# A change to a kernel

A Trainium2 kernel in raw Bass. Each change is traced through the code before it is run; then its result is given, and at the end why.

## The inputs

From the reference program:

~~~python
kernel_name = 'mk_decoder_postln_d1_seqx_r8_5a9664'
~~~

The reference program's inputs, by name, type and shape:

~~~text
x: float32 [64, 64, 128]
ctx_1024: float32 [64, 64, 128]
L0_attn_mask: bool [4, 256]
L0_attn_W_qk: float32 [128, 1024]
L0_attn_W_v: float32 [128, 128]
L0_attn_W_out: float32 [128, 128]
L0_attn_b_out: float32 [128]
L0_attn_conv: float32 [8, 21]
L0_xattn_w_igate: float32 [4, 384]
L0_xattn_b_igate: float32 [4]
L0_xattn_w_fgate: float32 [4, 384]
L0_xattn_b_fgate: float32 [4]
L0_xattn_ln_weight: float32 [128]
L0_ffn_shared_up: float32 [1, 128, 512]
L0_ffn_shared_down: float32 [1, 512, 128]
L0_ffn_routed_up: float32 [8, 128, 512]
L0_ffn_routed_down: float32 [8, 512, 128]
L0_ffn_router_w: float32 [128, 8]
~~~

## The kernel

This version passes the check below. Parts that the changes do not touch are left out, as marked.

~~~python
import concourse.bass as bass
from concourse import mybir
from contextlib import ExitStack
F32 = mybir.dt.float32
F32R = mybir.dt.float32r
BF16 = mybir.dt.bfloat16
I32 = mybir.dt.int32
ALU = mybir.AluOpType
ACT = mybir.ActivationFunctionType
AX = mybir.AxisListType
P = 128
B, S, D = 64, 64, 128
NT = B * S // P
GT = 4
NG = NT // GT
W = GT * P
H, DQ = 8, 64
DV = D // H
MAXPOS = 10
NH, DH = 4, 32
FF, E = 512, 8
FC = FF // P
FILL_TILES = 2 * NT + E
SLOT_TILES = FILL_TILES - 1
EARLY = 24
IN_LOOP = 56
LATE = SLOT_TILES - EARLY
ROW = D + 2
GATE, DEST = D, D + 1
DUMP = 9
REG = B * S + P
NR = NG // 2
RT = 2 * GT
BIG = 1e30
LN_EPS = 1e-5
N_CONST, N_TABLES = 20, 27
class Steps:
    def __init__(self, eng, sem):
        self.eng, self.sem, self.base, self.n = eng, sem, 0, 0
    def __call__(self, ins):
        self.n += 1
        ins.then_inc(self.sem, 1)
        self.eng.wait_ge(self.sem, self.base + self.n)
    def start(self, base):
        self.base, self.n = base, 0
def pause(eng, sem, value, passed):
    eng.wait_ge(sem, value)
    eng.sem_inc(passed, 1)
def spread(ap, shape):
    return ap.unsqueeze(len(shape) - 1).broadcast_to(shape)
def decoder_layer(nc, x, ctx_in, w_qk, w_v, w_out, b_out, conv, w_ig, b_ig, w_fg, b_fg, ln_w,
                  sh_up, sh_down, ro_up, ro_down, router_w, out):
    es = ExitStack()
    def sb(name, shape, dt=F32):
        return es.enter_context(nc.sbuf_tensor(name, shape, dt))
    def sem(name):
        return es.enter_context(nc.semaphore(name))
    pair = es.enter_context(nc.psum_tensor("pair", [P, 2, 512], F32))
    bank = [pair[:, n, :] for n in range(2)]
    bank += [es.enter_context(nc.psum_tensor(f"bank{n}", [P, 512], F32)) for n in range(2, 8)]
    x_tok = x.rearrange("(t a) s d -> (a s) t d", a=2)
    ctx_tok = ctx_in.rearrange("(t a) s d -> (a s) t d", a=2)
    out_tok = out.rearrange("(t a) s d -> (a s) t d", a=2)
    conv_pad = nc.dram_tensor("conv_pad", (H, P), F32, kind="Internal").ap()
    slots = nc.dram_tensor("slots", (E * REG + FILL_TILES * P, ROW), F32, kind="Internal").ap()
    routed = nc.dram_tensor("routed", (2 * B * S + DUMP * P, D), F32, kind="Internal").ap()
    tkr = sb("tkr", [P, NT, ROW])
    tok = tkr[:, :, 0:D]
    x2T = sb("x2T", [P, NT * P])
    wup = sb("wup", [P, E * FF])
    wdn = sb("wdn", [P, E * FC * D])
    sup = sb("sup", [P, FF])
    sdn = sb("sdn", [P, FC, D])
    ident = sb("ident", [P, P])
    identb = sb("identb", [P, P], BF16)
# ... lines 76 to 91 left out
    HR = P // GT
# ... lines 93 to 98 left out
    xT = sb("xT", [P, W])
    zbuf = sb("zbuf", [P, max(H * W, NT * ROW)])
    z = [a[:, 0:H * W].rearrange("p (h w) -> p h w", h=H) for a in (zbuf, wup)]
    tk1 = zbuf[:, 0:NT * ROW].rearrange("p (t r) -> p t r", r=ROW)
    prob = sb("prob", [P, GT, H * S])
    wqk = prob[:, 0:2, :].rearrange("p a b -> p (a b)")
# ... lines 105 to 151 left out
    hrs = sb("hrs", [P, GT * NH])
    mvf = sb("mvf", [P, NT, 2])
    lnf = sb("lnf", [P, NT])
    rstdf = sb("rstdf", [P, NT])
    shift = sb("shift", [P, NT])
    lg = sb("lg", [P, RT, E])
    m8 = sb("m8", [P, RT])
# ... lines 159 to 163 left out
    io_e = sb("io_e", [P, E])
    io_128 = sb("io_128", [1, NT])
    io_full = sb("io_full", [1, NT])
    io_tau = sb("io_tau", [1, LATE])
    io_reg = sb("io_reg", [1, E])
# ... lines 169 to 174 left out
    slotf = sb("slotf", [P, 2, RT])
    slot = sb("slot", [P, 2, NT], I32)
    one8 = sb("one8", [1, E])
    cnt = sb("cnt", [1, E])
    padi = sb("padi", [1, E], I32)
    gt = sb("gt", [1, E, NT])
    ntile = sb("ntile", [1, E])
    ctile = sb("ctile", [1, E])
# ... lines 183 to 189 left out
    texp = sb("texp", [1, LATE])
    texpi = sb("texpi", [1, SLOT_TILES], I32)
    toff = sb("toff", [1, LATE])
    toffi = sb("toffi", [1, SLOT_TILES], I32)
    prefill = x2T[:, 0:DUMP * ROW].rearrange("p (b r) -> p b r", r=ROW)
    shT = [qblk[a][:, :, :, :].rearrange("p n h s -> p (n h s)").rearrange("p (c w) -> p c w", w=W) for a in range(2)]
    NX = 8
# ... lines 197 to 207 left out
    res_ok stat_ok mv_ok lnv_ok rstd_ok x1_ok asteps cs_ok x1T_ps x1T_ok cT_ps cT_ok g_ps
    vc_ps nrm_ok nsq_ok fabs_ok fexp_ok flog_ok igsteps al_ok rh_ok mrow_ok emx_ok floor_ok qblk_ok
    vals_ok dd_ps decay_ok c_ok u_ps h_ok hsq_ok hva_ok hn_ok hln_ok hrs_ok res1_ok mv1_ok lnv1_ok
    rstd1_ok x2_ok bsteps x2T_ps lg_ps lg_ok lmax_ok lexp_ok tokb_ok lnd_ok fl_ps hlw_ok
    tk_ok x2e_ok shift_ok rsteps hotb_ok rank_ps rk_ok slot_ok cnt_ok toff_ok st_pad iota_ok
    pre_ok shu_ps sh_ok shd_ps shk_ps base_ok xr_ps xrT_ok up_ps wst_ok hT_ok y_ps y_ok passed_pool
    passed_dve passed_act passed_pe mv2_ok lnv2_ok rstd2_ok fina_ok find_ok tot_ps st_fin st_out""".split()
    s = {n: sem(n) for n in names}
# ... lines 216 to 219 left out
    def g4(t):
        return bass.ds(t, GT)
    SH_BANK = [0, 1, 7, 3]
    FIN_BANK = [4, 5, 0, 1, 2, 3, 6, 7]
    A_TILES = [(3, g + 1) for g in range(NG - 3)] + [(4, NG - 2), (0, NG - 2), (4, NG - 1)]
    D_TILES = [(1, g + 1) for g in range(NG - 3)] + [(0, NG - 3), (4, NG - 2), (0, NG - 2)]
    def total(t):
        g, k = t // GT, t % GT
        return bank[FIN_BANK[g]][:, k * D:(k + 1) * D]
    def x_bank(g):
        return bank[4 if g == 0 else 0]
    def c_bank(g):
        return bank[5 if g == 0 else 1]
    block = es.enter_context(nc.Block())
    @block.sync
    def _(sp):
        def load_x(g):
            r = slice(g * GT, g * GT + GT)
            if g > 1:
                sp.wait_ge(s["ld_tok"], 16 * (g - 1))
            sp.dma_start(tok[:, r, :], x_tok[:, r, :]).then_inc(s["ld_tok1" if g == 1 else "ld_tok"], 16)
        sp.dma_start(cin[:, :], conv).then_inc(s["ld_conv"], 16)
        load_x(0)
# ... lines 243 to 262 left out
        sp.dma_start(sdn[:, :, :], sh_down[0].rearrange("(c p) h -> p c h", p=P)).then_inc(s["ld_sh"], 16)
        sp.dma_start(wdn[:, :].rearrange("p (e c h) -> p e c h", e=E, c=FC),
                     ro_down.rearrange("e (c p) h -> p e c h", p=P)).then_inc(s["ld_wdn"], 16)
        def context(g):
            if g > 0:
                sp.wait_ge(s["cT_ps"], g)
            sp.dma_start(cs[:, :, :], ctx_tok[:, g * GT:g * GT + GT, :]).then_inc(s["cs_ok"], 16)
        def second_copy(g):
            r = slice(g * GT, g * GT + GT)
            sp.wait_ge(s["x2_ok"], GT * g + GT)
            if g > 0:
                sp.wait_ge(s["tk_ok"], 16 * g)
            sp.dma_start(tk1[:, r, 0:D], tok[:, r, :]).then_inc(s["tk_ok"], 16)
# ... lines 276 to 283 left out
        def load_slots(t, n):
            row = sp.value_load(toffi[0:1, bass.ds(t, 1)], min_val=0, max_val=E * REG + (SLOT_TILES - 1) * P)
            sp.dma_start(xr[n][:, :], slots[bass.ds(row, P), :]).then_inc(ld_xr[n], 16)
        def slot_loop(lo, hi):
            with sp.Fori(lo, hi) as i:
                for n in range(NX):
                    sp.wait_ge(sc_y[n % 4], 16 * (2 * i - 1 + n // 4))
                    load_slots(i * NX + n, n)
# ... lines 292 to 297 left out
        for e in range(E):
            row = sp.value_load(padi[0:1, e:e + 1], min_val=0, max_val=E * REG - P)
            sp.dma_start(slots[bass.ds(row, P), :], slots[E * REG + e * P:E * REG + e * P + P, :]).then_inc(s["st_pad"], 16)
        slot_loop(1, EARLY // NX)
        sp.wait_ge(s["toff_ok"], 2)
        sp.wait_ge(s["st_pad"], 16 * E)
        for b in range(NR // 2, NR):
            sp.wait_ge(scat[b], 16 * 2 * RT)
        slot_loop(EARLY // NX, SLOT_TILES // NX)
        for n in range(SLOT_TILES % NX):
            sp.wait_ge(sc_y[n % 4], 16 * (2 * (SLOT_TILES // NX) - 1 + n // 4))
            load_slots(SLOT_TILES - SLOT_TILES % NX + n, n)
        for n in range(4):
            sp.wait_ge(sc_y[n], 16 * len(range(n, SLOT_TILES, 4)))
        for g in range(NG):
            r = slice(g * GT, g * GT + GT)
            if g >= 2:
                sp.wait_ge(ld_y[max(g - 3, 0)], 32)
            for k, y in enumerate((y0, y1)):
                sp.dma_start(y[:, r, :], routed[k * B * S:(k + 1) * B * S, :].rearrange("(p t) d -> p t d", t=NT)[:, r, :])\
                    .then_inc(ld_y[g], 16)
        for g in range(NG):
# ... lines 320 to 325 left out
    def _(pool):
        st = Steps(pool, s["const_p"])
        def x_lo(g, q):
            pool.wait_ge(s["xhi_ok"], g + 1)
            pool.wait_ge(s["z_ps"], H * g)
            pool.wait_ge(s["xT_ok"], g + 1)
            pool.tensor_tensor(xT_lo[:, :], xTp[q][:, :], xT_hi[:, :], ALU.subtract).then_inc(s["xlo_ok"], 1)
        def bias_in(g):
            r = g4(g * GT) if not isinstance(g, int) else slice(g * GT, g * GT + GT)
            pool.wait_ge(s["ld_attn"], 16 * 3)
            pool.wait_ge(s["xT_ps"], g + 1)
            pool.tensor_tensor(tok[:, r, :], tok[:, r, :], bout[:, :].unsqueeze(1).broadcast_to([P, GT, D]), ALU.add)\
                .then_inc(s["tokb_ok"], 1)
# ... lines 339 to 349 left out
                                  pattern=[[0, NH], [1, S]], channel_multiplier=-1))
        st(pool.memset(trib[:, :], 1.0))
        st(pool.affine_select(out=trib[:, :], in_=trib[:, :], compare_op=ALU.is_gt, fill=0.0, base=0,
                              pattern=[[1, P]], channel_multiplier=-1))
        st(pool.memset(cen[:, :], -1.0 / DH))
        for h in range(NH):
            v = cen[:, h * DH:(h + 1) * DH]
            st(pool.affine_select(out=v, in_=v, compare_op=ALU.is_ge, fill=0.0, base=-h * DH, pattern=[[0, DH]], channel_multiplier=1))
            st(pool.affine_select(out=v, in_=v, compare_op=ALU.is_ge, fill=0.0, base=(h + 1) * DH - 1, pattern=[[0, DH]], channel_multiplier=-1))
        st(pool.tensor_tensor(cen[:, :], cen[:, :], ident[:, :], ALU.add))
        st(pool.iota(io_e[:, :], [[-1, E]], base=E, channel_multiplier=0, allow_small_or_imprecise_dtypes=True))
        st(pool.iota(io_128[:, :], [[P, NT]], base=0, channel_multiplier=0, allow_small_or_imprecise_dtypes=True))
        st(pool.iota(io_reg[:, :], [[REG, E]], base=0, channel_multiplier=0, allow_small_or_imprecise_dtypes=True))
        st(pool.iota(io_full[:, :], [[P, NT]], base=P - 1, channel_multiplier=0, allow_small_or_imprecise_dtypes=True))
        st(pool.iota(io_tau[:, :], [[1, LATE]], base=0, channel_multiplier=0, allow_small_or_imprecise_dtypes=True))
        st(pool.iota(ext[:, :, 0], [[REG, E]], base=0, channel_multiplier=0, allow_small_or_imprecise_dtypes=True))
        st(pool.iota(tkr[:, :, :].bitcast(I32)[:, :, DEST], [[1, NT]], base=0, channel_multiplier=NT))
        bias_in(0)
        x_lo(1, 1)
        bias_in(1)
        st(pool.memset(prefill[:, :, :], 0.0))
        pool.iota(prefill[:, :, :].bitcast(I32)[:, :, DEST], [[P, DUMP]], base=2 * B * S,
                  channel_multiplier=1).then_inc(s["pre_ok"], 1)
        for q in range(2):
            pool.memset(qblk[q][:, :, :, :], 0.0).then_inc(s["qzero_ok"], 1)
        with pool.Fori(1, NG // 2) as i:
            for n in range(2):
                bias_in(2 * i + n)
                x_lo(2 * i + n, n)
        def weighted(g):
            pool.wait_ge(s["h_ok"], 2 * g + 2)
            if g > 0:
                pool.wait_ge(s["res1_ok"], g)
            pool.tensor_tensor(hlw[:, :, :].rearrange("p (k h) d -> p k (h d)", k=GT),
                               hst[g % 2][:, :, :].rearrange("p (k h) d -> p k (h d)", k=GT),
                               lnw[:, :].unsqueeze(1).broadcast_to([P, GT, D]), ALU.mult).then_inc(s["hlw_ok"], 1)
        def scatter(n):
            t, k = n // 2, n % 2
            g = t // GT
            if n % (2 * GT) == 0:
                pool.wait_ge(s["slot_ok"], g // 2 + 1)
                pool.wait_ge(s["tk_ok"], 16 * (g + 1))
            pool.indirect_dma_start(slots, bass.IndirectOffsetOnAxis(ap=slot[:, k, t:t + 1], axis=0),
                                    (tkr, tk1)[k][:, t, :], None).then_inc(scat[g // 2], 16)
        def in_group(g):
            first = 2 * GT * (g - 5)
            pool.wait_ge(s["dd_ps"], GT * g + 1)
            scatter(first)
            pool.wait_ge(s["dd_ps"], GT * g + 2)
            scatter(first + 1)
            pool.wait_ge(s["dd_ps"], GT * g + 3)
            scatter(first + 2)
            pool.wait_ge(s["u_ps"], GT * g + 1)
            scatter(first + 3)
            pool.wait_ge(s["dd_ps"], GT * g + 4)
            scatter(first + 4)
            pool.wait_ge(s["u_ps"], GT * g + 2)
            scatter(first + 5)
            pool.wait_ge(s["lg_ps"], g - 1)
            scatter(first + 6)
            pool.wait_ge(s["u_ps"], GT * g + 4)
            scatter(first + 7)
        def in_shared(g):
            first = 2 * GT * 3 + 2 + 4 * (g - 1)
            pool.wait_ge(s["shu_ps"], FC * g + 2)
            scatter(first)
            pool.wait_ge(s["shu_ps"], FC * g + FC)
            scatter(first + 1)
            pool.wait_ge(s["shk_ps"], 3 * (g - 1) + 2)
            scatter(first + 2)
            pool.wait_ge(s["shd_ps"], g)
            scatter(first + 3)
        pool.wait_ge(s["s_ps"], NT)
        pool.iota(tk1[:, :, :].bitcast(I32)[:, :, DEST], [[1, NT]], base=B * S, channel_multiplier=NT).then_inc(s["iota_ok"], 1)
        pool.wait_ge(s["iota_ok"], 1)
        for g in range(1, NG + 1):
            weighted(g - 1)
            if 5 <= g < NG:
                in_group(g)
        pool.wait_ge(s["x2T_ps"], NG - 1)
        scatter(2 * GT * 3)
        pool.wait_ge(s["lg_ps"], NG - 1)
        scatter(2 * GT * 3 + 1)
        for g in range(1, NG):
            in_shared(g)
        pool.wait_ge(s["shk_ps"], 3 * (NG - 1) + 2)
        scatter(IN_LOOP - 2)
        pool.wait_ge(s["shd_ps"], NG)
        scatter(IN_LOOP - 1)
        def rows_out(t, n):
            pause(pool, s["y_ok"], t + 1, s["passed_pool"])
            pool.indirect_dma_start(routed, bass.IndirectOffsetOnAxis(ap=xr[n][:, :].bitcast(I32)[:, DEST:DEST + 1], axis=0),
                                    yr[n % 4][:, :], None).then_inc(sc_y[n % 4], 16)
        for t in range(2 * NX):
            rows_out(t, t % NX)
            if t % 2 == 0 and IN_LOOP + t // 2 < 2 * NT:
                scatter(IN_LOOP + t // 2)
        with pool.Fori(2, SLOT_TILES // NX) as i:
            for n in range(NX):
                rows_out(NX * i + n, n)
        for n in range(SLOT_TILES % NX):
            rows_out(SLOT_TILES - SLOT_TILES % NX + n, n)
    @block.scalar
    def _(act):
        def x_hi(g, q):
            act.wait_ge(s["xT_ok"], g + 1)
            act.wait_ge(s["z_ps"], H * g)
            act.activation(xT_hi[:, :], xTp[q][:, :], ACT.Copy).then_inc(s["xhi_ok"], 1)
        def x_evac(g, q):
            act.wait_ge(s["xT_ps"], g + 1)
            act.activation(xTp[q][:, :], bank[7][:, :], ACT.Copy).then_inc(s["xT_ok"], 1)
        def z_evac(g, h, q):
            act.wait_ge(s["z_ps"], H * g + h + 1)
            act.activation(z[q][:, h, :], bank[4 + h % 2][:, :], ACT.Copy).then_inc(s["z_ok"], 1)
        def exps(g, k):
            act.wait_ge(s["logit_ok"], GT * g + k + 1)
            act.activation(prob[:, k, :], prob[:, k, :], ACT.Exp).then_inc(s["exp_ok"], 1)
        def pT_evac(g, k):
            act.wait_ge(s["pT_ps"], GT * g + k + 1)
            act.activation(probT[:, :], bank[6][:, :], ACT.Copy).then_inc(s["pT_ok"], 1)
        def oT_evac(g, k):
            act.wait_ge(s["oT_ps"], GT * g + k + 1)
            act.activation(oT[:, :], bank[2 + k % 2][:, 136:136 + P], ACT.Copy).then_inc(s["oT_ok"], 1)
        def rsqrt(mv_sem, need, src, ln_out, ln_sem, r_out, r_sem, count):
            act.wait_ge(mv_sem, need)
            act.activation(ln_out, src, ACT.Ln, bias=eps[:, 0:1]).then_inc(ln_sem, 1)
            act.wait_ge(ln_sem, count)
            act.activation(r_out, ln_out, ACT.Exp, scale=-0.5).then_inc(r_sem, 1)
        def v_evac(g, first):
            act.wait_ge(s["v_ps"], g + 1)
            if not first:
                act.wait_ge(s["av_ps"], GT * g)
            for half in range(2):
                r = slice(half * S, half * S + S)
                act.activation(vblk[r, :, half, 0:DV], bank[7][r, :].rearrange("p (n d) -> p n d", d=DV),
                               ACT.Copy).then_inc(s["v_ok"], 1)
        def turned_x(g):
            act.wait_ge(s["x1T_ps"], g + 1)
            act.activation(xTp[g % 2][:, :], x_bank(g)[:, :], ACT.Copy).then_inc(s["x1T_ok"], 1)
        def turned_ctx(g):
            act.wait_ge(s["cT_ps"], g + 1)
            act.activation(cT[g % 2][:, :], c_bank(g)[:, :], ACT.Copy).then_inc(s["cT_ok"], 1)
        def queries(g, h):
            r = slice(h * DH, (h + 1) * DH)
            act.activation(qblk[g % 2][r, :, h, :], x_bank(g)[r, :].rearrange("p (n s) -> p n s", s=S),
                           ACT.Copy).then_inc(s["qblk_ok"], 1)
        def values(g):
            act.wait_ge(s["vc_ps"], g + 1)
            act.activation(vals[g % 2][:, :, :, 0:DH], c_bank(g)[:, :].rearrange("p (k h d) -> p k h d", k=GT, h=NH),
                           ACT.Copy).then_inc(s["vals_ok"], 1)
        def gates(g):
            act.wait_ge(s["g_ps"], g + 1)
            act.activation(flog[:, :], bank[7][:, 0:P], ACT.Abs, bias=bf[:, 0:1]).then_inc(s["fabs_ok"], 1)
            act.activation(fpre[:, :], bank[7][:, 0:P], ACT.Identity, bias=bf[:, 0:1])
            act.wait_ge(s["fabs_ok"], g + 1)
            act.activation(flog[:, :], flog[:, :], ACT.Exp, scale=-1.0).then_inc(s["fexp_ok"], 1)
            act.wait_ge(s["fexp_ok"], g + 1)
            act.activation(flog[:, :], flog[:, :], ACT.Ln, bias=1.0).then_inc(s["flog_ok"], 1)
        def maxima(g):
            act.wait_ge(s["mrow_ok"], g + 1)
            act.activation(emx[:, :], mrow[:, :], ACT.Exp, scale=-1.0).then_inc(s["emx_ok"], 1)
            for h in range(NH):
                act.activation(rh[g % 2][:, :, h, :], amax[:, :].rearrange("p (a s) -> p a s", a=2), ACT.Identity,
                               scale=row[:, NH + h:NH + h + 1], bias=row[:, h:h + 1]).then_inc(s["rh_ok"], 1)
# ... lines 514 to 558 left out
        def rsqrt_a(g):
            rsqrt(s["mv_ok"], GT * g + GT, mv[:, :, 1], lnv[:, :], s["lnv_ok"], rstd[:, :], s["rstd_ok"], g + 1)
# ... lines 561 to 567 left out
        for w in range(2):
            for e in range(2):
                act.activation(wq_cut[0][:, w, :, e, :], wqk_cut[:, w, :, e, :], ACT.Copy,
                               scale=DQ ** -0.5 if w == 0 else 1.0).then_inc(s["wq_ok"], 1)
        act.wait_ge(s["xlo_ok"], 1)
        x_evac(0, 0)
# ... lines 574 to 579 left out
        group_a(0, 0, True, first=True)
        with act.Fori(0, (NG - 4) // 2) as i:
            for n in range(2):
                group_a(2 * i + 1 + n, 1 - n, True)
# ... lines 584 to 592 left out
        def x2_keep(g):
            act.wait_ge(s["x2T_ps"], g + 1)
            act.activation(x2T[:, g * W:(g + 1) * W], bank[2][:, :], ACT.Copy).then_inc(s["x2e_ok"], 1)
        def probabilities(r):
            act.wait_ge(s["lmax_ok"], r + 1)
            act.activation(lg[:, :, :], lg[:, :, :], ACT.Exp).then_inc(s["lexp_ok"], 1)
        def floors(g):
            act.wait_ge(s["fl_ps"], g + 1)
            act.activation(floor[g % 2][:, :, :], bank[7][:, 2 * P:3 * P].rearrange("p (k r) -> p k r", k=GT)[:, :, 0:NH],
                           ACT.Copy).then_inc(s["floor_ok"], 1)
        def decays(g, k):
            act.wait_ge(s["dd_ps"], GT * g + k + 1)
            act.activation(decay[:, k % 2, :], bank[3 + k % 2][:, 256:512], ACT.Exp).then_inc(s["decay_ok"], 1)
        def heads_of(j):
            return bank[5 + j][:, 0:264].rearrange("p (n d) -> p n d", d=DH + 1)[:, :, 0:DH]
        def heads_keep(g):
            act.wait_ge(s["nrm_ok"], g + 1)
            if g >= 2:
                act.wait_ge(s["hlw_ok"], g - 1)
            for j in range(2):
                act.activation(hst[g % 2][:, 8 * j:8 * j + 8, :], heads_of(j), ACT.Copy).then_inc(s["h_ok"], 1)
        def squares(g):
            for j in range(2):
                act.activation(hsq[:, 8 * j:8 * j + 8, :], heads_of(j), ACT.Square).then_inc(s["hsq_ok"], 1)
            act.activation(nsq[:, :], nrm[:, :, :].rearrange("p k h -> p (k h)"), ACT.Square, scale=LN_EPS ** 0.5,
                           bias=neps[:, 0:1]).then_inc(s["nsq_ok"], 1)
        def rsqrt_h(g):
            act.wait_ge(s["hva_ok"], g + 1)
            act.activation(hln[:, :], hva[:, :], ACT.Ln).then_inc(s["hln_ok"], 1)
            act.wait_ge(s["hln_ok"], g + 1)
            act.activation(hrs[:, :], hln[:, :], ACT.Exp, scale=-0.5).then_inc(s["hrs_ok"], 1)
        def rsqrt_x(g):
            rsqrt(s["mv1_ok"], GT * g + GT, mv[:, :, 1], lnv[:, :], s["lnv1_ok"], rstd[:, :], s["rstd1_ok"], g + 1)
        def group_b(g):
# ... lines 627 to 660 left out
            if g == NG - 1:
                rsqrt_x(g - 1)
            if g >= 3 and g % 2 == 1:
                probabilities((g - 3) // 2)
            if second:
                turned_x(g + 2)
        def x2_high(g):
            if g >= 2:
                act.wait_ge(s["shu_ps"], FC * (g - 1))
            act.wait_ge(s["x2e_ok"], g + 1)
            act.activation(x2_hi[g % 2], x2T[:, g * W:(g + 1) * W], ACT.Copy).then_inc(s["xhi_ok"], 1)
# ... lines 672 to 685 left out
        def shared_gelu(g):
            for c in range(FC):
                act.wait_ge(s["shu_ps"], FC * g + c + 1)
                act.activation(shT[g % 2][:, c, :], bank[SH_BANK[c]][:, :], ACT.Gelu).then_inc(s["sh_ok"], 1)
        x2_keep(NG - 2)
# ... lines 691 to 703 left out
        def gelu(t, n):
            act.wait_ge(s["up_ps"], t + 1)
            act.activation(hT[:, n % 2, :], bank[2 + n % 2][:, :], ACT.Gelu).then_inc(s["hT_ok"], 1)
        with act.Fori(0, SLOT_TILES // 2) as i:
            for n in range(2):
                gelu(2 * i + n, n)
        if SLOT_TILES % 2:
            gelu(SLOT_TILES - 1, 0)
        act.preload_act_table_set("natural_log_exp_and_others")
        def last_rstd(g):
            r = slice(g * GT, g * GT + GT)
            act.wait_ge(s["mv2_ok"], GT * g + GT)
            act.activation(lnf[:, r], mvf[:, r, 1], ACT.Ln, bias=eps[:, 0:1]).then_inc(s["lnv2_ok"], 1)
            act.wait_ge(s["lnv2_ok"], g + 1)
            act.activation(rstdf[:, r], lnf[:, r], ACT.Exp, scale=-0.5).then_inc(s["rstd2_ok"], 1)
        def last_act(g):
            act.wait_ge(s["shift_ok"], min(g + 1, NG - 1))
            for t in range(g * GT, g * GT + A_TILES[g][0]):
                m = act.activation(fin[:, t, :], total(t), ACT.Identity, scale=rstdf[:, t:t + 1], bias=shift[:, t:t + 1])
            m.then_inc(s["fina_ok"], 1)
# ... lines 724 to 730 left out
    def _(pe):
        mm = pe.matmul
        def warm(n):
            for _ in range(n):
                mm(bank[4][:, 0:P], ident[:, :], ident[:, :], start=True, stop=True)
        def x_turn(g):
            if g == 0:
                pe.wait_ge(s["ld_tok"], 16)
            if g == 1:
                pe.wait_ge(s["ld_tok1"], 16)
                pe.wait_ge(s["xT_ok"], 1)
            if g >= 2:
                pe.wait_ge(s["ld_tok"], 16 * g)
                pe.wait_ge(s["v_ok"], 2 * (g - 1))
            for k in range(GT):
                m = pe.transpose(bank[7][:, k * P:(k + 1) * P], tok[:, g * GT + k, :], ident[:, :])
            m.then_inc(s["xT_ps"], 1)
        def z_mm(g, h):
            if h == 0:
                pe.wait_ge(s["xlo_ok"], g + 1)
            if g > 0 or h >= 2:
                pe.wait_ge(s["z_ok"], H * g + h - 1)
            mm(bank[4 + h % 2][:, :], wq_hi[:, h, :], xT_hi[:, :], start=True, stop=False)
            mm(bank[4 + h % 2][:, :], wq_lo[:, h, :], xT_hi[:, :], start=False, stop=False)
            mm(bank[4 + h % 2][:, :], wq_hi[:, h, :], xT_lo[:, :], start=False, stop=True).then_inc(s["z_ps"], 1)
        def proj(g, k):
            pe.wait_ge(s["oT_ok"], GT * g + k + 1)
            mm(bank[2 + k % 2][:, 264:264 + D], oT[:, :], wo[:, :], start=True, stop=True).then_inc(s["pr_ps"], 1)
        def out_turn(g, k):
            pe.wait_ge(s["o_ok"], GT * g + k + 1)
            pe.transpose(bank[2 + k % 2][:, 136:136 + P], o[:, :], ident[:, :]).then_inc(s["oT_ps"], 1)
# ... lines 762 to 774 left out
        def values(g):
            pe.wait_ge(s["xT_ok"], min(g + 2, NG))
            for k in range(GT):
                for a in range(2):
                    for half in range(2):
                        m = mm(bank[7][half * S:(half + 1) * S, k * P + a * 64:k * P + a * 64 + 64],
                               xTp[g % 2][:, k * P + a * S:k * P + a * S + S],
                               wv[:, :].rearrange("p (j e d) -> p e j d", e=2, d=DV)[:, half],
                               start=True, stop=True)
            m.then_inc(s["v_ps"], 1)
        def prob_turn(g, k):
            pe.wait_ge(s["exp_ok"], GT * g + k + 1)
            pe.wait_ge(s["pT_ok"], GT * g + k + 1)
            for j in range(4):
                m = pe.transpose(bank[6][:, j * P:(j + 1) * P], prob[:, k, j * P:(j + 1) * P], ident[:, :])
            m.then_inc(s["pT_ps"], 1)
        def heads(g, k):
            pe.wait_ge(s["pT_ok"], GT * g + k + 2)
            pe.wait_ge(s["res_ok"], GT * g + k + 3)
            if k == 0:
                pe.wait_ge(s["v_ok"], 2 * g + 2)
            for j in range(4):
                for a in range(2):
                    m = mm(bank[2 + k % 2][a * S:(a + 1) * S, j * 34:j * 34 + 34],
                           probT[:, j * P + a * S:j * P + a * S + S],
                           vblk[:, k * 8 + a * 4 + j, :, :], start=True, stop=True)
            m.then_inc(s["av_ps"], 1)
# ... lines 802 to 853 left out
        def turn_ctx(g):
            if g > 0:
                pe.wait_ge(s["vals_ok"], g)
            pe.wait_ge(s["cs_ok"], 16 * (g + 1))
            for k in range(GT):
                m = pe.transpose(c_bank(g)[:, k * P:(k + 1) * P], cs[:, k, :], ident[:, :])
            m.then_inc(s["cT_ps"], 1)
        def turn_x(g):
            if g > 0:
                pe.wait_ge(s["qblk_ok"], NH * g)
            pe.wait_ge(s["x1_ok"], GT * g + GT)
            for k in range(GT):
                m = pe.transpose(x_bank(g)[:, k * P:(k + 1) * P], tok[:, g * GT + k, :], ident[:, :])
            m.then_inc(s["x1T_ps"], 1)
        def centred(g):
            for k in range(GT):
                m = mm(c_bank(g)[:, k * P:(k + 1) * P], cT[g % 2][:, k * P:(k + 1) * P], cen[:, :], start=True, stop=True)
            m.then_inc(s["vc_ps"], 1)
        def gates(g):
            pe.wait_ge(s["x1T_ok"], g + 1)
            pe.wait_ge(s["cT_ok"], g + 1)
            if g > 0:
                pe.wait_ge(s["floor_ok"], g)
            for ty in range(2):
                for n, src in enumerate((xTp[g % 2], cT[g % 2])):
                    for k in range(GT):
                        m = mm(bank[7][k * HR:(k + 1) * HR, ty * P:(ty + 1) * P], wg[n][:, ty, :], src[:, k * P:(k + 1) * P],
                               start=(n == 0), stop=(n == 1), skip_group_check=True)
            m.then_inc(s["g_ps"], 1)
# ... lines 883 to 908 left out
        out_turn(NG - 1, 2)
        pe.wait_ge(s["read_ok"], NT)
        turn_ctx(1)
        heads(NG - 1, 3)
# ... lines 913 to 916 left out
        def floors(g):
            pause(pe, s["emx_ok"], g + 1, s["passed_pe"])
            pe.transpose(bank[7][:, 2 * P:3 * P], emx[:, :], ident[:, :]).then_inc(s["fl_ps"], 1)
# ... lines 920 to 937 left out
        def av(g, k):
            q = g % 2
            if k == 0:
                pe.wait_ge(s["vals_ok"], g + 1)
            if g > 0 and k % 2 == 0:
                pe.wait_ge(s["hsq_ok"], 2 * g - 1 + k // 2)
            pause(pe, s["c_ok"], GT * g + k + 1, s["passed_pe"])
            for h in range(NH):
                for a in range(2):
                    r = slice(a * S, (a + 1) * S)
                    c = (k % 2) * 132 + h * 33
                    m = mm(bank[5 + k // 2][r, c:c + 33], cmat[r, k % 2, h * S:(h + 1) * S],
                           vals[q][r, k, h, :], start=True, stop=True)
            m.then_inc(s["u_ps"], 1)
        def x2_turn(g):
            pe.wait_ge(s["x2_ok"], GT * g + GT)
            if g > 0:
                pe.wait_ge(s["lg_ok"], g)
            if g >= 2:
                pe.wait_ge(s["rk_ok"], min(g // 2, NR - 2) if g < NG - 2 else (g + 1) // 2 - 1)
            for k in range(GT):
                m = pe.transpose(bank[2][:, k * P:(k + 1) * P], tok[:, g * GT + k, :], ident[:, :])
            m.then_inc(s["x2T_ps"], 1)
        def router(g):
            pe.wait_ge(s["x2e_ok"], g + 1)
            for k in range(GT):
                m = mm(bank[2][:, k * E:(k + 1) * E], x2T[:, g * W + k * P:g * W + (k + 1) * P], rw[:, :], start=True, stop=True)
            m.then_inc(s["lg_ps"], 1)
        def ranks(r):
            pe.wait_ge(s["hotb_ok"], r + 1)
            pe.wait_ge(s["lg_ok"], 2 * r + 2 if r != NR - 2 else NG - 1)
            hb = hotb[:, :, :].rearrange("p t e -> p (t e)")
            mm(bank[2][:, 0:RT * E], trib[:, :], hb, start=True, stop=True)
            mm(bank[2][:, RT * E:2 * RT * E], onesb[:, :], hb, start=True, stop=True).then_inc(s["rank_ps"], 1)
        def sh_up_mm(g, chunks=range(FC)):
            for c in chunks:
                if g >= 1:
                    pe.wait_ge(s["sh_ok"], FC * (g - 1) + c + 1)
                if c == 0:
                    pe.wait_ge(s["xlo_ok"], NG + 2 + g)
                u, f = bank[SH_BANK[c]][:, :], slice(c * P, (c + 1) * P)
                mm(u, sup_hi[:, f], x2_hi[g % 2], start=True, stop=False)
                mm(u, sup_lo[:, f], x2_hi[g % 2], start=False, stop=False)
                mm(u, sup_hi[:, f], x2_lo[g % 2], start=False, stop=True).then_inc(s["shu_ps"], 1)
        def group_b(g):
            now, last = 0 <= g < NG, 0 <= g - 2 < NG
# ... lines 984 to 988 left out
            if after:
                gates(g + 1)
            if g >= 4 and g % 2 == 0:
                ranks((g - 4) // 2)
            if after:
# ... lines 994 to 1017 left out
            if g == NG - 1:
                pe.wait_ge(s["c_ok"], NT - 1)
                sh_up_mm(0, [3])
            if last:
# ... lines 1022 to 1024 left out
            if now:
                av(g, 3)
        pe.wait_ge(s["res_ok"], NT + GT)
        for g in range(NG):
            group_b(g)
        def sh_down_mm(g):
            pe.wait_ge(s["sh_ok"], FC * g + FC)
            if g >= 2:
                pe.wait_ge(s["base_ok"], g - 1)
            for k in range(GT):
                for c in range(FC):
                    m = mm(bank[4 + g % 2][:, k * D:(k + 1) * D], shT[g % 2][:, c, k * P:(k + 1) * P], sdn[:, c, :],
                           start=(c == 0), stop=(c == FC - 1))
                m.then_inc(s["shk_ps"] if k < GT - 1 else s["shd_ps"], 1)
        def hot_pe(n):
            for _ in range(n):
                mm(bank[4][:, 0:P], ident[:, :], ident[:, :], start=True, stop=True)
        pe.wait_ge(s["c_ok"], NT)
        hot_pe(8)
        x2_turn(NG - 2)
# ... lines 1045 to 1060 left out
        def expert(t):
            return pe.value_load(texpi[0:1, bass.ds(t, 1)], min_val=0, max_val=E - 1)
        def turn(t, n, i):
            pe.wait_ge(ld_xr[n % NX], 16 * (i + 1))
            if not (isinstance(t, int) and t < 2):
                pe.wait_ge(s["xrT_ok"], t - 1)
            pe.transpose(bank[n % 2][:, 0:P], xr[n % NX][:, 0:D], ident[:, :]).then_inc(s["xr_ps"], 1)
        def up(t, n):
            pe.wait_ge(s["wst_ok"], t + 1)
            pe.wait_ge(s["xrT_ok"], t + 1)
            if not (isinstance(t, int) and t < 2):
                pe.wait_ge(s["hT_ok"], t - 1)
            for c in range(FC):
                m = mm(bank[2 + n % 2][:, c * P:(c + 1) * P], wst[:, n % 2, c * P:(c + 1) * P], xrT[:, n % 2, :],
                       start=True, stop=True)
            m.then_inc(s["up_ps"], 1)
        def down(t, n):
            e = expert(t)
            pe.wait_ge(s["hT_ok"], t + 1)
            if not (isinstance(t, int) and t < 2):
                pe.wait_ge(s["y_ok"], t - 1)
            for c in range(FC):
                m = mm(bank[6 + n % 2][:, 0:D], hT[:, n % 2, c * P:(c + 1) * P],
                       wdn[:, bass.ds(e * (FC * D) + c * D, D)], start=(c == 0), stop=(c == FC - 1))
            m.then_inc(s["y_ps"], 1)
        def step(t, n, i, lo=True, hi=True):
            if hi:
                turn(t, n, i)
            if (not isinstance(t, int)) or (t >= 1 and t - 1 < SLOT_TILES):
                up(t - 1, n - 1)
            if (not isinstance(t, int)) or (t >= 2 and t - 2 < SLOT_TILES):
                down(t - 2, n - 2)
        def base_in(g):
            if g == 0:
                pe.wait_ge(s["base_ok"], NG)
            if g == 2:
                pe.wait_ge(s["xrT_ok"], SLOT_TILES)
            if g == 4:
                pe.wait_ge(s["hT_ok"], SLOT_TILES)
            if g == 6:
                pe.wait_ge(s["y_ok"], SLOT_TILES)
            mm(bank[FIN_BANK[g]][:, :], ident[:, :], tok[:, g * GT:g * GT + GT, :], start=True, stop=False, skip_group_check=True)
        def sums(g):
            r = slice(g * GT, g * GT + GT)
            pe.wait_ge(ld_y[g], 32)
            mm(bank[FIN_BANK[g]][:, :], ident[:, :], y0[:, r, :], start=False, stop=False, skip_group_check=True)
            mm(bank[FIN_BANK[g]][:, :], ident[:, :], y1[:, r, :], start=False, stop=True, skip_group_check=True).then_inc(s["tot_ps"], 1)
        pe.wait_ge(s["sh_ok"], FC * NG)
        sh_down_mm(NG - 1)
        pe.wait_ge(s["toff_ok"], 1)
# ... lines 1111 to 1114 left out
        for t in range(NX):
            step(t, t, 0, hi=t >= 2)
        with pe.Fori(1, EARLY // NX) as i:
            for n in range(NX):
                step(i * NX + n, n, i)
        pe.wait_ge(s["toff_ok"], 2)
        with pe.Fori(EARLY // NX, SLOT_TILES // NX) as i:
            for n in range(NX):
                step(i * NX + n, n, i)
        for t in range(SLOT_TILES - SLOT_TILES % NX, SLOT_TILES + 2):
            step(t, t, t // NX, hi=t < SLOT_TILES)
        for g in range(NG):
            base_in(g)
# ... lines 1128 to 1130 left out
    def _(dve):
# ... lines 1132 to 1149 left out
        for w in range(2):
            for e in range(2):
                dve.wait_ge(s["wq_ok"], 2 * w + e + 1)
                stt(wq_cut[1][:, w, :, e, :], wqk_cut[:, w, :, e, :], DQ ** -0.5 if w == 0 else 1.0, wq_cut[0][:, w, :, e, :],
                    ALU.mult, ALU.subtract).then_inc(s["wqlo_ok"], 1)
        for q in range(2):
# ... lines 1156 to 1182 left out
        def layernorm(g, mv_sem, rstd_sem, src, dst, done):
            dve.wait_ge(rstd_sem, g + 1)
            for k in range(GT):
                tsc(dst[:, k, :], src[:, k, :], mv[:, k, 0:1], rstd[:, k:k + 1],
                    ALU.subtract, ALU.mult).then_inc(done, 1)
        def scores(g, k, st):
            dve.wait_ge(s["s_ps"], GT * g + k + 1)
            p3 = prob[:, k, :].rearrange("p (h j) -> p h j", h=H)
            tt(prob[:, k, :].rearrange("p (e x) -> p e x", e=2), pair[:, :, 0:256],
               bias[:, :, :].rearrange("p (e c) j -> p e (c j)", e=2), ALU.add).then_inc(s["read_ok"], 1)
            dve.wait_ge(s["read_ok"], GT * g + k + 1)
            st(dve.tensor_reduce(negmax[:, k, :], p3, AX.X, ALU.max))
            tt(p3, p3, spread(negmax[:, k, :], [P, H, S]), ALU.subtract).then_inc(s["logit_ok"], 1)
        def head_out(g, k, st):
            dve.wait_ge(s["av_ps"], GT * g + k + 1)
            u = bank[2 + k % 2][:, 0:136].rearrange("p (h d) -> p h d", h=H)
            st(dve.reciprocal(rden[:, k, :], u[:, :, DV]))
            tt(o[:, :].rearrange("p (h d) -> p h d", h=H), u[:, :, 0:DV],
               spread(rden[:, k, :], [P, H, DV]), ALU.mult).then_inc(s["o_ok"], 1)
        def residual(g, k):
            dve.wait_ge(s["pr_ps"], GT * g + k + 1)
            if k == 0:
                dve.wait_ge(s["tokb_ok"], g + 1)
            tt(res[:, k, :], bank[2 + k % 2][:, 264:264 + D], tok[:, g * GT + k, :], ALU.add).then_inc(s["res_ok"], 1)
            dve.wait_ge(s["res_ok"], GT * g + k + 1 + GT)
            dve.bn_stats(stats[:, k, :], res[:, k, :]).then_inc(s["stat_ok"], 1)
            pause(dve, s["stat_ok"], GT * g + k + 1, s["passed_dve"])
            dve.bn_aggr(mv[:, k, :], stats[:, k, :]).then_inc(s["mv_ok"], 1)
        ast = Steps(dve, s["asteps"])
        A_STEPS = 2 * GT
        def x1_out(g):
            layernorm(g, s["mv_ok"], s["rstd_ok"], res, tok[:, g4(g * GT), :], s["x1_ok"])
            dve.wait_ge(s["x1_ok"], GT * g + GT)
        ist = Steps(dve, s["igsteps"])
        I_STEPS = 4
# ... lines 1218 to 1231 left out
        def group_a(g, first=False, last=False):
            ast.start(0 if first else g * A_STEPS - 1)
            scores(g, 0, ast)
            if not first:
# ... lines 1236 to 1250 left out
            residual(g, 1)
            assert ast.n == A_STEPS - (1 if first else 0)
        group_a(0, first=True)
        with dve.Fori(1, NG - 1) as g:
            group_a(g)
        group_a(NG - 1, last=True)
# ... lines 1257 to 1263 left out
        def score(g, k):
            t = GT * g + k
            dve.wait_ge(s["decay_ok"], t + 1)
            if t >= 2:
                dve.wait_ge(s["u_ps"], t - 1)
            stt(cmat[:, k % 2, :], bank[3 + k % 2][:, 0:256], DH ** -0.5, decay[:, k % 2, :],
                ALU.mult, ALU.mult).then_inc(s["c_ok"], 1)
        def normaliser(g):
            dve.wait_ge(s["u_ps"], GT * g + GT)
            dve.wait_ge(s["floor_ok"], g + 1)
            for j in range(2):
                u = bank[5 + j][:, 0:264].rearrange("p (n d) -> p n d", d=DH + 1)
                m = dve.tensor_reduce(nrm[:, 2 * j:2 * j + 2, :].rearrange("p k h -> p (k h)"), u[:, :, DH:DH + 1], AX.X, ALU.max,
                                      apply_absolute_value=True)
                if j == 1:
                    bst(m)
            stt(nrm[:, :, :], floor[g % 2][:, :, :], 1e11, nrm[:, :, :], ALU.min, ALU.max).then_inc(s["nrm_ok"], 1)
        def logits_out(g):
            if g >= 2 and g % 2 == 0:
                dve.wait_ge(s["hotb_ok"], g // 2)
            pause(dve, s["lg_ps"], g + 1, s["passed_dve"])
            dve.tensor_copy(lg[:, (g % 2) * GT:(g % 2) * GT + GT, :], bank[2][:, 0:GT * E].rearrange("p (k e) -> p k e", k=GT)).then_inc(s["lg_ok"], 1)
        def variance(g):
            dve.wait_ge(s["hsq_ok"], 2 * g + 2)
            bst(dve.tensor_reduce(hva[:, :], hsq[:, :, :], AX.X, ALU.add))
            dve.wait_ge(s["nsq_ok"], g + 1)
            stt(hva[:, :], hva[:, :], 1.0 / DH, nsq[:, :], ALU.mult, ALU.add).then_inc(s["hva_ok"], 1)
        def residual_b(g):
            dve.wait_ge(s["hrs_ok"], g + 1)
            dve.wait_ge(s["hlw_ok"], g + 1)
            tt(hlw[:, :, :], hlw[:, :, :], spread(hrs[:, :], [P, GT * NH, DH]), ALU.mult).then_inc(s["hn_ok"], 1)
            dve.wait_ge(s["hn_ok"], g + 1)
            h3 = hlw[:, :, :].rearrange("p (k h) d -> p k (h d)", k=GT)
            tt(res[:, :, :], h3, tok[:, g4(g * GT), :], ALU.add).then_inc(s["res1_ok"], 1)
            dve.wait_ge(s["res1_ok"], g + 1)
        def moments_b(g):
            for k in range(GT):
                m = dve.bn_stats(stats[:, k, :], res[:, k, :])
            m.then_inc(s["lnd_ok"], 1)
            pause(dve, s["lnd_ok"], g + 1, s["passed_dve"])
            for k in range(GT):
                dve.bn_aggr(mv[:, k, :], stats[:, k, :]).then_inc(s["mv1_ok"], 1)
        def x2_out(g):
            layernorm(g, s["mv1_ok"], s["rstd1_ok"], res, tok[:, g * GT:g * GT + GT, :], s["x2_ok"])
# ... lines 1308 to 1310 left out
        def route_logits(b):
            dve.wait_ge(s["lg_ok"], 2 * b + 2)
            r(dve.tensor_reduce(m8[:, :], lg[:, :, :], AX.X, ALU.max))
            tt(lg[:, :, :], lg[:, :, :], spread(m8[:, :], full), ALU.subtract).then_inc(s["lmax_ok"], 1)
# ... lines 1315 to 1333 left out
        def rank_out(b):
            dve.wait_ge(s["rank_ps"], b + 1)
            dve.tensor_copy(rk[:, :, :, :].rearrange("p k t e -> p (k t e)"), bank[2][:, 0:2 * RT * E]).then_inc(s["rk_ok"], 1)
        def route_slots(b):
            dve.wait_ge(s["rk_ok"], b + 1)
            fl = lambda a: a[:, :, :].rearrange("p e t -> p (e t)")
            r(dve.tensor_copy(ext[:, :, 1:RT + 1], rk[:, 1, :, :].rearrange("p t e -> p e t")))
            r(dve.tensor_tensor_scan(fl(cume), fl(segm), fl(ext), 0.0, ALU.mult, ALU.add))
            r(dve.tensor_copy(ext[:, :, 0], cume[:, :, RT]))
            r(tt(sl[:, :, :], rk[:, 0, :, :], cume[:, :, 0:RT].rearrange("p e t -> p t e"), ALU.add))
            r(tt(sel[:, :, :, :], sl[:, :, :].unsqueeze(1).broadcast_to([P, 2, RT, E]), hot[:, :, :, :], ALU.mult))
            r(dve.tensor_reduce(slotf[:, :, :], sel[:, :, :, :], AX.X, ALU.add))
            dve.tensor_copy(slot[:, :, b * RT:b * RT + RT], slotf[:, :, :]).then_inc(s["slot_ok"], 1)
        def tiles_of(rows, edge):
            r(tt(cnt[:, :], rows, io_reg[:, :], ALU.subtract))
            r(tt(gt[:, :, :], spread(cnt[:, :], [1, E, NT]), edge[:, :].unsqueeze(1).broadcast_to([1, E, NT]), ALU.is_gt))
            r(dve.tensor_reduce(ntile[:, :], gt[:, :, :], AX.X, ALU.add))
        def table(lo, n, tau):
            tiles, to = [1, n, E], slice(lo, lo + n)
            r(tt(tcmp[:, 0:n, :], ctile[:, :].unsqueeze(1).broadcast_to(tiles), spread(io_tau[:, 0:n], tiles), ALU.is_le))
            r(dve.tensor_reduce(texp[:, 0:n], tcmp[:, 0:n, :], AX.X, ALU.add))
            r(tsc(texp[:, 0:n], texp[:, 0:n], float(E - 1), None, ALU.min))
            r(dve.tensor_copy(texpi[:, to], texp[:, 0:n]))
            r(tt(tcmp[:, 0:n, :], tcmp[:, 0:n, :], skip[:, :].unsqueeze(1).broadcast_to(tiles), ALU.mult))
            r(dve.tensor_reduce(toff[:, 0:n], tcmp[:, 0:n, :], AX.X, ALU.add))
            r(stt(toff[:, 0:n], tau[:, 0:n], float(P), toff[:, 0:n], ALU.mult, ALU.add))
            dve.tensor_copy(toffi[:, to], toff[:, 0:n]).then_inc(s["toff_ok"], 1)
        def half_counts():
            dve.wait_ge(s["slot_ok"], NR // 2)
            r(dve.tensor_copy(half[:, :], cume[0:1, :, RT]))
        def early_table():
            tiles_of(half[:, :], io_full)
            r(dve.tensor_tensor_scan(ctile[:, :], one8[:, :], ntile[:, :], 0.0, ALU.mult, ALU.add))
            r(tsc(skip[:, :], ntile[:, :], -float(P), float(REG), ALU.mult, ALU.add))
            r(dve.memset(capf[:, 0:1], 0.0))
            r(tsc(capf[:, 1:E + 1], ctile[:, :], float(EARLY), None, ALU.min))
            r(dve.memset(used[:, E:E + 1], 0.0))
            r(tt(used[:, 0:E], capf[:, 1:E + 1], capf[:, 0:E], ALU.subtract))
            r(tt(more[:, :], used[:, 1:E + 1], used[:, 0:E], ALU.subtract))
            r(tsc(tau0[:, :], io_tau[:, :], used[:, 0:1], None, ALU.add))
            table(0, EARLY, io_tau)
        def late_table():
            dve.wait_ge(s["slot_ok"], NR)
            last = cume[0:1, :, RT]
            dve.tensor_copy(padi[:, :], last).then_inc(s["cnt_ok"], 1)
            tiles_of(last, io_128)
            r(tt(ntile[:, :], ntile[:, :], used[:, 0:E], ALU.subtract))
            r(dve.tensor_tensor_scan(ctile[:, :], one8[:, :], ntile[:, :], 0.0, ALU.mult, ALU.add))
            r(tt(ntile[:, :], more[:, :], ntile[:, :], ALU.subtract))
            r(tsc(skip[:, :], ntile[:, :], float(P), float(REG), ALU.mult, ALU.add))
            dve.wait_ge(s["toff_ok"], 1)
            table(EARLY, LATE, tau0)
        def base(g):
            dve.wait_ge(s["shd_ps"], g + 1)
            dve.wait_ge(scat[g // 2], 16 * 2 * RT)
            dve.wait_ge(s["tk_ok"], 16 * (g + 1))
            tg = tok[:, g * GT:g * GT + GT, :]
            stt(tg, tg, 2.0, bank[4 + g % 2][:, :].rearrange("p (k d) -> p k d", k=GT),
                ALU.mult, ALU.add).then_inc(s["base_ok"], 1)
        def group_b(g):
            now, before, last, after = 0 <= g < NG, 0 <= g - 1 < NG, 0 <= g - 2 < NG, 0 <= g + 1 < NG
            placed, chosen = g >= 4 and g % 2 == 0, g >= 3 and g % 2 == 1
            if now:
                score(g, 0)
# ... lines 1398 to 1430 left out
        def x2_low(g):
            dve.wait_ge(s["xhi_ok"], NG + 2 + g)
            if g >= 2:
                dve.wait_ge(s["shu_ps"], FC * (g - 1))
            tt(x2_lo[g % 2], x2T[:, g * W:(g + 1) * W], x2_hi[g % 2], ALU.subtract).then_inc(s["xlo_ok"], 1)
        dve.wait_ge(s["const_p"], N_TABLES)
# ... lines 1437 to 1470 left out
        def x_out(t, n):
            dve.wait_ge(s["xr_ps"], t + 1)
            dve.tensor_copy(xrT[:, n % 2, :], bank[n % 2][:, 0:P]).then_inc(s["xrT_ok"], 1)
        def w_out(t, n):
            e = dve.value_load(texpi[0:1, bass.ds(t, 1)], min_val=0, max_val=E - 1)
            if not (isinstance(t, int) and t < 2):
                pause(dve, s["up_ps"], t - 1, s["passed_dve"])
            dve.tensor_copy(wst[:, n % 2, :], wup[:, bass.ds(e * FF, FF)]).then_inc(s["wst_ok"], 1)
        def y_out(t, n, times):
            dve.wait_ge(s["y_ps"], t + 1)
            if not (isinstance(t, int) and t < 4):
                dve.wait_ge(sc_y[n % 4], 16 * times)
            tsc(yr[n % 4][:, :], bank[6 + n % 2][:, 0:D], xr[n % NX][:, GATE:GATE + 1], None,
                ALU.mult).then_inc(s["y_ok"], 1)
        def step(t, n, i):
            known = isinstance(t, int)
            if not known or 2 <= t < SLOT_TILES:
                w_out(t, n)
                x_out(t, n)
            if not known or (t >= 2 and t - 2 < SLOT_TILES):
                y_out(t - 2, n - 2, (t - 2) // 4 if known else 2 * i + (n - 2) // 4)
# ... lines 1492 to 1509 left out
        def statistics(g):
            dve.wait_ge(s["tot_ps"], g + 1)
            if g >= 1:
                dve.wait_ge(s["mv2_ok"], GT * g)
            for k in range(GT):
                m = dve.bn_stats(stats[:, k, :], total(g * GT + k))
            m.then_inc(s["stat_ok"], 1)
            pause(dve, s["stat_ok"], NT + g + 1, s["passed_dve"])
            for k in range(GT):
                dve.bn_aggr(mvf[:, g * GT + k, :], stats[:, k, :]).then_inc(s["mv2_ok"], 1)
        def shifts(g):
            r = slice(g * GT, g * GT + GT)
            dve.wait_ge(s["rstd2_ok"], g + 1)
            stt(shift[:, r], mvf[:, r, 0], -1.0, rstdf[:, r], ALU.mult, ALU.mult).then_inc(s["shift_ok"], 1)
        def fourth(g, lo, hi):
            if g != NG - 2:
                dve.wait_ge(s["fina_ok"], A_TILES[g][1])
            for t in range(g * GT + lo, g * GT + hi):
                m = tsc(fin[:, t, :], total(t), mvf[:, t, 0:1], rstdf[:, t:t + 1], ALU.subtract, ALU.mult)
            if hi == GT:
                m.then_inc(s["find_ok"], 1)
# ... lines 1531 to 1542 left out
_INS = ['x', 'ctx_1024', 'L0_attn_W_qk', 'L0_attn_W_v', 'L0_attn_W_out', 'L0_attn_b_out', 'L0_attn_conv',
        'L0_xattn_w_igate', 'L0_xattn_b_igate', 'L0_xattn_w_fgate', 'L0_xattn_b_fgate', 'L0_xattn_ln_weight',
        'L0_ffn_shared_up', 'L0_ffn_shared_down', 'L0_ffn_routed_up', 'L0_ffn_routed_down', 'L0_ffn_router_w']
def kernel(**inputs):
# ... lines 1547 to 1552 left out
    for name in _INS:
        a = _np.ascontiguousarray(inputs[name])
        arrays[f"in_{name}"] = a
        args.append(nc.dram_tensor(f"in_{name}", a.shape, _mybir.dt.from_np(a.dtype), kind="ExternalInput").ap())
    out = nc.dram_tensor("out_x", (64, 64, 128), _mybir.dt.float32, kind="ExternalOutput").ap()
# ... lines 1558 to 1561 left out
~~~

## The check

Each version is built for the chip and then run in the instruction-level simulator with its race detector on. The run must end, and the outputs must be finite and agree with the reference within bounds. A version can fail by a data race, a semaphore race, a deadlock, NaN or inf, wrong values, a read of memory that it has not written, or a refusal by the build. The simulator fills memory that was never written with NaN and refuses most reads of bytes that still belong to an earlier tile.

## Change 1, to the kernel above

~~~diff
--- before.py
+++ after.py
@@ -23,7 +23,7 @@
 FILL_TILES = 2 * NT + E
 SLOT_TILES = FILL_TILES - 1
 EARLY = 24
-IN_LOOP = 56
+AHEAD, IN_LOOP = 25, 57
 LATE = SLOT_TILES - EARLY
 ROW = D + 2
 GATE, DEST = D, D + 1
@@ -392,25 +392,26 @@
             pool.indirect_dma_start(slots, bass.IndirectOffsetOnAxis(ap=slot[:, k, t:t + 1], axis=0),
                                     (tkr, tk1)[k][:, t, :], None).then_inc(scat[g // 2], 16)
         def in_group(g):
-            first = 2 * GT * (g - 5)
+            first = 7 * (g - 5)
             pool.wait_ge(s["dd_ps"], GT * g + 1)
             scatter(first)
             pool.wait_ge(s["dd_ps"], GT * g + 2)
             scatter(first + 1)
+            if g < NG - 1:
+                pool.wait_ge(s["vc_ps"], g + 2)
+            else:
+                pool.wait_ge(s["shu_ps"], 2)
+            scatter(first + 2)
             pool.wait_ge(s["dd_ps"], GT * g + 3)
-            scatter(first + 2)
-            pool.wait_ge(s["u_ps"], GT * g + 1)
             scatter(first + 3)
             pool.wait_ge(s["dd_ps"], GT * g + 4)
             scatter(first + 4)
-            pool.wait_ge(s["u_ps"], GT * g + 2)
+            pool.wait_ge(s["u_ps"], GT * g + 3)
             scatter(first + 5)
-            pool.wait_ge(s["lg_ps"], g - 1)
+            pool.wait_ge(s["u_ps"], GT * g + 4)
             scatter(first + 6)
-            pool.wait_ge(s["u_ps"], GT * g + 4)
-            scatter(first + 7)
         def in_shared(g):
-            first = 2 * GT * 3 + 2 + 4 * (g - 1)
+            first = AHEAD + 4 * (g - 1) + (1 if g > 2 else 0)
             pool.wait_ge(s["shu_ps"], FC * g + 2)
             scatter(first)
             pool.wait_ge(s["shu_ps"], FC * g + FC)
@@ -427,12 +428,19 @@
             if 5 <= g < NG:
                 in_group(g)
         pool.wait_ge(s["x2T_ps"], NG - 1)
-        scatter(2 * GT * 3)
+        scatter(AHEAD - 3)
         pool.wait_ge(s["lg_ps"], NG - 1)
-        scatter(2 * GT * 3 + 1)
+        scatter(AHEAD - 2)
+        pool.wait_ge(s["shu_ps"], FC + 1)
+        scatter(AHEAD - 1)
         for g in range(1, NG):
             in_shared(g)
-        pool.wait_ge(s["shk_ps"], 3 * (NG - 1) + 2)
+            if g == 2:
+                pool.wait_ge(s["lg_ps"], NG)
+                scatter(AHEAD + 8)
+        pool.wait_ge(s["shk_ps"], 3 * (NG - 1) + 1)
+        scatter(IN_LOOP - 3)
+        pool.wait_ge(s["shk_ps"], 3 * (NG - 1) + 3)
         scatter(IN_LOOP - 2)
         pool.wait_ge(s["shd_ps"], NG)
         scatter(IN_LOOP - 1)
@@ -440,11 +448,11 @@
             pause(pool, s["y_ok"], t + 1, s["passed_pool"])
             pool.indirect_dma_start(routed, bass.IndirectOffsetOnAxis(ap=xr[n][:, :].bitcast(I32)[:, DEST:DEST + 1], axis=0),
                                     yr[n % 4][:, :], None).then_inc(sc_y[n % 4], 16)
-        for t in range(2 * NX):
+        for t in range(EARLY):
             rows_out(t, t % NX)
-            if t % 2 == 0 and IN_LOOP + t // 2 < 2 * NT:
-                scatter(IN_LOOP + t // 2)
-        with pool.Fori(2, SLOT_TILES // NX) as i:
+            if t % 3 == 0 and IN_LOOP + t // 3 < 2 * NT:
+                scatter(IN_LOOP + t // 3)
+        with pool.Fori(EARLY // NX, SLOT_TILES // NX) as i:
             for n in range(NX):
                 rows_out(NX * i + n, n)
         for n in range(SLOT_TILES % NX):
~~~

### Trace

1. The diff, hunk by hunk.
   - Constants: `IN_LOOP = 56` becomes `AHEAD, IN_LOOP = 25, 57`. These only index scatters.
   - `in_group`: `first` becomes `7 * (g - 5)`. There are seven scatters instead of eight. Waits on `lg_ps` and on two `u_ps` counts go; waits on `vc_ps`, `shu_ps` and `u_ps` GT*g+3 come in.
   - `in_shared`: `first` becomes `AHEAD + 4 * (g - 1) + (1 if g > 2 else 0)`.
   - Between the groups: scatters `AHEAD - 3`, `AHEAD - 2`, `AHEAD - 1`, the last behind `shu_ps` FC+1.
   - Inside the shared loop: scatter `AHEAD + 8` after g == 2, behind `lg_ps` NG. After the loop: `IN_LOOP - 3`, `- 2`, `- 1` behind `shk_ps` and `shd_ps`.
   - `rows_out` loop: EARLY trips unrolled instead of 2*NX, a scatter on every third trip, and `Fori` starting at EARLY // NX.
   The buffers touched are `slots`, `routed`, `slot`, `tkr`, `tk1`, `xr`, `yr`; the semaphores incremented are `scat[*]` and `sc_y[*]`.

2. Constants: NT = 32, NG = 8, GT = 4, RT = 8, NR = 4, E = 8, SLOT_TILES = 71, NX = 8, EARLY = 24. A scatter number n stands for token tile t = n // 2 and choice k = n % 2. It increments `scat[g // 2]` by 16, with g = t // GT. Each `scat[b]` therefore covers the 16 numbers 16b to 16b+15, and its full value is 16 * 16 = 256.

3. Old coverage, as a baseline: `in_group` 5, 6, 7 gives 0..7, 8..15, 16..23. Then come 24 and 25. `in_shared` 1..7 gives 26..53. Then come 54 and 55, and trips 0, 2, ..., 14 give 56..63. All 64 numbers appear once.

4. New `in_group`. With `first = 7 * (g - 5)`, g = 5 starts at 0, g = 6 at 7, g = 7 at 14. The body issues `first`, +1, +2, +3, +4, +5, +6. The results are 0..6, 7..13, 14..20. The loop `if 5 <= g < NG: in_group(g)` calls it three times, so 21 scatters are issued and the last is 20.

5. The lines after it: `scatter(AHEAD - 3)` is 22, `scatter(AHEAD - 2)` is 23, `scatter(AHEAD - 1)` is 24. Question: who issues number 21? Number 20 is the last from the groups and 22 is the next. The remaining calls have to be enumerated before this is settled.

6. `in_shared`: g = 1 gives 25..28 and g = 2 gives 29..32. Then `scatter(AHEAD + 8)` gives 33. At g = 3, first = 25 + 8 + 1 = 34, giving 34..37. g = 4 gives 38..41, g = 5 gives 42..45, g = 6 gives 46..49, g = 7 gives 50..53. Then `IN_LOOP - 3` = 54, 55, 56. In the unrolled loop t = 0, 3, 6, ..., 18 give 57..63; t = 21 would give 64 and is stopped by `IN_LOOP + t // 3 < 2 * NT`. No call yields 21. The count is 21 + 3 + 8 + 1 + 20 + 3 + 7 = 63 of 64.

7. Could an unseen line issue it? `scatter` is a local function of the Pool block. From its definition to the block's end the Pool code is printed whole, so no hidden call exists there.

8. Consequence of the missing 21: t = 10, k = 1, g = 2, hence `scat[1]`. Numbers 16..31 without 21 are 15 scatters, so `scat[1]` ends at 240. The Trainium skill (DMA: Bandwidth & Descriptors) states that a DMA's completion brings its semaphore up by 16 over its engines, with only the full count meaning all data landed. Nothing shown adds another 16 to `scat[1]`.

9. Who waits for 256 on `scat[1]`? VectorE's `base(g)` has `dve.wait_ge(scat[g // 2], 16 * 2 * RT)`. For g = 2 this is `scat[1]` >= 256, which stays at 240. So `base_ok` cannot pass 2. On TensorE `sh_down_mm(g)` waits for `base_ok` >= g - 1 when g >= 2; g = 4 needs 3. TensorE stops there at the latest.

10. The stop spreads. Pool's `in_shared(5)` waits for `shk_ps` >= 3 * 4 + 2 = 14, which needs two increments from `sh_down_mm(4)`; only 12 arrive before it. Pool therefore blocks there. Later Pool work, `scat[2]`, `scat[3]` and the routed rows, does not finish. Even if the call of `base` in the left-out VectorE lines sits elsewhere, `base_in(0)` waits for `base_ok` >= NG, and all eight `base` calls are needed to meet it.

11. The other waits, checked for an earlier failure. The guard `if n % (2 * GT) == 0` takes `slot_ok` and `tk_ok`. Number 8 now falls in g = 6 as `first + 1`, 16 in g = 7 as `first + 2`, 24 after the groups, 32 at the end of `in_shared(2)`, 40 in `in_shared(4)`, 48 in `in_shared(6)`, 56 after the shared loop. Pool issues in number order, so each number follows its group's guard. Number 21 is no multiple of 8, so no guard is lost, and reads of `slot`, `tkr` and `tk1` stay behind these waits.

12. The new `vc_ps` wait at g + 2 is 7 and 8 for g = 5 and 6, and `centred` makes at most NG = 8 increments, so the values exist. `shu_ps` 2 for g = 7 needs two chunks of `sh_up_mm(0, ...)`; some of its calls are left out, so their position is not judged. An earlier block there would also be a hang.

13. `shk_ps` 22 and 24: `sh_down_mm` gives 3 per group over 8 groups, so 24 is reachable in count. `lg_ps` NG is reached by eight `router` calls. In the `rows_out` loop, 24 unrolled plus `Fori(3, 8)` of 8 trips plus 7 is 71, matching SLOT_TILES. Indices n = t % NX and n % 4 agree with the old ones.

14. Weighing: the index gap at 21 is certain on every schedule, since it comes from Python constants. It leaves `scat[1]` 16 short, and `base(2)` waits for ever, well before any output is formed from the missing row. The moved scatters show no race that would be met earlier. The forecast is a hang.

Verdict before the run: it deadlocks (chance of passing: 3 in 100).

### Result

The version deadlocked.

~~~text
DeadlockException: Deadlock detected!
simulate(): machine quiescent with 33 timeline(s) still parked — deadlock:
  core 0 I-1214: parked on SemWait { wait: SyncWait { sync_type: semaphore, id: 207, ant_name: Some("shu_ps"), wait_mode: sem_ge_imm, wait_value: Some(22), wait_reg: None }, receive_overhead_ns: 8 }
  core 0 I-132: parked on SemWait { wait: SyncWait { sync_type: semaphore, id: 203, ant_name: Some("toff_ok"), wait_mode: sem_ge_imm, wait_value: Some(1), wait_reg: None }, receive_overhead_ns: 0 }
  core 0 I-2397: parked on SemWait { wait: SyncWait { sync_type: semaphore, id: 207, ant_name: Some("shu_ps"), wait_mode: sem_ge_imm, wait_value: Some(21), wait_reg: None }, receive_overhead_ns: 8 }
  core 0 I-5328: parked on SemWait { wait: SyncWait { sync_type: semaphore, id: 126, ant_name: Some("xlo_ok"), wait_mode: sem_ge_imm, wait_value: Some(15), wait_reg: None }, receive_overhead_ns: 29 }
[cut]
~~~

## Trying a fix

Steps 4 to 9 found it: number 21 is never issued, so `scat[1]` ends at 240 and `base(2)` waits. In the message, `shu_ps` 22 is Pool in `in_shared(5)`, 21 is `shared_gelu(5)`, and `xlo_ok` 15 is `sh_up_mm(5)`, likely starved by VectorE. The message is cut.

~~~diff
--- before.py
+++ after.py
@@ -429,4 +429,5 @@
                 in_group(g)
         pool.wait_ge(s["x2T_ps"], NG - 1)
+        scatter(AHEAD - 4)
         scatter(AHEAD - 3)
         pool.wait_ge(s["lg_ps"], NG - 1)
~~~

`scatter(AHEAD - 4)` issues 21 between 20 and 22, so all 64 numbers occur once and `scat[1]` reaches 256. The guards taken at 16 cover it, and every later number keeps its place, unlike a shift of `AHEAD` and `IN_LOOP`, which would push 63 to trip 21. The remaining risk is a second fault in the moved scatters around left-out VectorE calls of `base`, hidden so far; that seems small. Chance of passing: 91 in 100.

The patched version passed the check.

The patched version passed the check; it was not run on a chip. Number 21 now goes out behind the `x2T_ps` wait, right before 22, so the patch cures the fault. It adds no wait and keeps all the moved scatters.

## Why change 1 failed

The rule is in `base`: it waits for `16 * 2 * RT` = 256 on `scat[g // 2]`, so each block of 16 scatter numbers has to be issued whole. Before the change `first` was 8 * (g - 5) with eight scatters a call, and 21 was `first + 5` at g = 7.

A chip would hang too: in the printed code no other DMA raises `scat[1]`, and by the Trainium skill's DMA page a DMA's completion brings 16, so fifteen scatters leave it at 240, below the 256 that `base(2)` waits for. Not run there.

The trace in hindsight. The forecast of a deadlock was right, and for the right cause. Steps 4 to 6 decided it: the enumeration leaves only 21 out, 63 of 64, and the patched version, which issues exactly that number more, passes.

Step 10 is false on where Pool stops: "Pool's `in_shared(5)` waits for `shk_ps` >= 3 * 4 + 2 = 14" and "Pool therefore blocks there". The first wait of `in_shared(5)` is `shu_ps` FC*5 + 2 = 22, and the message parks there, two waits earlier.

Step 9's bound at `sh_down_mm(4)` holds. The message shows TensorE at `xlo_ok` 15, in `sh_up_mm(5)`, and it cannot have passed `sh_down_mm(4)`, whose wait for `base_ok` 3 is never met. The order of these calls is left out.

Step 12's doubt about `shu_ps` at g = 7 is settled: the run got past it, to `shu_ps` 22.

Step 13's "`Fori(3, 8)` of 8 trips" is wrong as written: the loop makes five passes of eight rows, 40, and 24 + 40 + 7 gives its total of 71, which is right.

Step 1's list of semaphores is incomplete: `rows_out` also raises `passed_pool` through `pause`. The deadlock does not turn on it.

To carry over. When hand-numbered DMA issues are redistributed over a schedule, list every index that the new calls yield and compare the count on each semaphore with the full value its waiter needs.
